# Start-up reorder: split weight-load semaphores, PE warm-up transposes, K and V projections moved to the idle `st` and `opv` PSUM banks with ScalarE sharing the copies, layer-norm steps interleaved into the schedule

A Trainium2 kernel in raw Bass, reviewed for correctness before it was run.

## The reference

~~~python
import numpy as np
import jax
import jax.numpy as jnp
def _softmax(x, axis=-1):
    return jax.nn.softmax(x, axis=axis)
def _gelu(x):
    return jax.nn.gelu(x, approximate=True)
def _silu(x):
    return jax.nn.silu(x)
def _sigmoid(x):
    return jax.nn.sigmoid(x)
def _layernorm(x, axis=-1, eps=1e-05):
    m = jnp.mean(x, axis=axis, keepdims=True)
    v = jnp.var(x, axis=axis, keepdims=True)
    return (x - m) / jnp.sqrt(v + eps)
def _scatter_add(tgt, idx, src, axis=0):
    return tgt.at[idx].add(src)
def _segment_sum(src, seg, n):
    return jax.ops.segment_sum(src, seg, n)
kernel_name = 'mk_xattn_ffn_d1_seqx_r8_1e18ba'
def setup_inputs(seed: int=0):
    np.random.seed(seed)
    _w = jnp.asarray
    def _rec_inputs():
        import jax
        import jax.numpy as jnp
        _rk = jax.random.key(seed)
        x = 7.22e-05 + 1 * jax.random.normal(jax.random.fold_in(_rk, 1), (4, 512, 128), jnp.float32)
        _lenS = 512 - jax.random.randint(jax.random.fold_in(_rk, 7), (4,), 0, max(1, 512 // 4) + 1, jnp.int32)
        _lenS2 = 77 - jax.random.randint(jax.random.fold_in(_rk, 8), (4,), 0, max(1, 77 // 4) + 1, jnp.int32)
        _ctx_768P = jax.random.normal(jax.random.fold_in(_rk, 11), (4, 16, 96), jnp.float32)
        _ctx_768c = jax.random.dirichlet(jax.random.fold_in(_rk, 511), 0.3 * jnp.ones((16,), jnp.float32), (4, 77))
        _ctx_768t = jnp.einsum('bsk,bkd->bsd', _ctx_768c, _ctx_768P)
        _ctx_768t = _ctx_768t * jax.lax.rsqrt(jnp.mean(jnp.square(_ctx_768t)) + 1e-12) * 0.953939
        ctx_768 = -0.000191848 + 0.999787 * (_ctx_768t + 0.3 * jax.random.normal(jax.random.fold_in(_rk, 611), (4, 77, 96), jnp.float32))
        return (x, ctx_768)
    x, ctx_768 = _rec_inputs()
    def _L0_xattn_setup():
        import jax, jax.numpy as jnp
        import numpy as np
        N_HEADS = 16
        key = jax.random.key(seed)
        ks = jax.random.split(key, 8)
        b, l, m = (8, 128, 128)
        d_embed, d_cross = (128, 96)
        s_q = 1.0 / np.sqrt(d_embed)
        s_kv = 1.0 / np.sqrt(d_cross)
        return {'x': jax.random.normal(ks[0], (b, l, d_embed), jnp.float32), 'y': jax.random.normal(ks[1], (b, m, d_cross), jnp.float32), 'Wq': jax.random.normal(ks[2], (d_embed, d_embed), jnp.float32) * s_q, 'bq': jax.random.normal(ks[3], (d_embed,), jnp.float32) * 0.01, 'Wkv': jax.random.normal(ks[4], (2 * d_embed, d_cross), jnp.float32) * s_kv, 'bkv': jax.random.normal(ks[5], (2 * d_embed,), jnp.float32) * 0.01, 'Wo': jax.random.normal(ks[6], (d_embed, d_embed), jnp.float32) * s_q, 'bo': jax.random.normal(ks[7], (d_embed,), jnp.float32) * 0.01}
    _L0_xattn_all = _L0_xattn_setup()
    _L0_xattn_in = {k: v for k, v in _L0_xattn_all.items() if k in ('Wq', 'bq', 'Wkv', 'bkv', 'Wo', 'bo')}
    del _L0_xattn_all
    def _L0_ffn_setup():
        import jax, jax.numpy as jnp
        import numpy as np
        B, S, H = (2, 256, 128)
        E, I, K = (8, 512, 2)
        def _moe_forward(x, gate_w, wg, wu, wd):
            b, s, h = x.shape
            x_flat = x.reshape(-1, h)
            logits = x_flat @ gate_w.T
            top_v, top_i = jax.lax.top_k(logits, K)
            probs = jax.nn.softmax(top_v.astype(jnp.float32), axis=-1).astype(logits.dtype)
            one_hot = jax.nn.one_hot(top_i, E, dtype=probs.dtype)
            combine = jnp.einsum('tk,tke->et', probs, one_hot)
            def body(acc, ws):
                wge, wue, wde, we = ws
                hidden = jax.nn.silu(x_flat @ wge.T) * (x_flat @ wue.T)
                return (acc + we[:, None] * (hidden @ wde.T), None)
            out, _ = jax.lax.scan(body, jnp.zeros_like(x_flat), (wg, wu, wd, combine))
            return out.reshape(b, s, h)
        key = jax.random.key(seed)
        ks = jax.random.split(key, 5)
        scale_h = 1.0 / np.sqrt(H)
        scale_i = 1.0 / np.sqrt(I)
        x = jax.random.normal(ks[0], (B, S, H), dtype=jnp.float32)
        gate_w = jax.random.normal(ks[1], (E, H), dtype=jnp.float32) * scale_h
        wg = jax.random.normal(ks[2], (E, I, H), dtype=jnp.float32) * scale_h
        wu = jax.random.normal(ks[3], (E, I, H), dtype=jnp.float32) * scale_h
        wd = jax.random.normal(ks[4], (E, H, I), dtype=jnp.float32) * scale_i
        return {'x': x, 'gate_w': gate_w, 'wg': wg, 'wu': wu, 'wd': wd}
    _L0_ffn_all = _L0_ffn_setup()
    _L0_ffn_in = {k: v for k, v in _L0_ffn_all.items() if k in ('gate_w', 'wg', 'wu', 'wd')}
    del _L0_ffn_all
    return {'x': x, 'ctx_768': ctx_768, 'L0_xattn_Wq': _L0_xattn_in['Wq'], 'L0_xattn_bq': _L0_xattn_in['bq'], 'L0_xattn_Wkv': _L0_xattn_in['Wkv'], 'L0_xattn_bkv': _L0_xattn_in['bkv'], 'L0_xattn_Wo': _L0_xattn_in['Wo'], 'L0_xattn_bo': _L0_xattn_in['bo'], 'L0_ffn_gate_w': _L0_ffn_in['gate_w'], 'L0_ffn_wg': _L0_ffn_in['wg'], 'L0_ffn_wu': _L0_ffn_in['wu'], 'L0_ffn_wd': _L0_ffn_in['wd']}
def reference(x, ctx_768, L0_xattn_Wq, L0_xattn_bq, L0_xattn_Wkv, L0_xattn_bkv, L0_xattn_Wo, L0_xattn_bo, L0_ffn_gate_w, L0_ffn_wg, L0_ffn_wu, L0_ffn_wd):
    import jax
    import jax.numpy as jnp
    def _L0_xattn_ref(x, y, Wq, bq, Wkv, bkv, Wo, bo):
        import jax, jax.numpy as jnp
        import numpy as np
        N_HEADS = 16
        b, l, d = x.shape
        m = y.shape[1]
        h = N_HEADS
        dh = d // h
        q = (jnp.einsum('bld,ed->ble', x, Wq) + bq).reshape(b, l, h, dh)
        kv = (jnp.einsum('bmc,ec->bme', y, Wkv) + bkv).reshape(b, m, h, 2 * dh)
        k, v = (kv[..., :dh], kv[..., dh:])
        scale = 1.0 / jnp.sqrt(jnp.asarray(dh, x.dtype))
        att = jax.nn.softmax(jnp.einsum('blhd,bmhd->blmh', q, k) * scale, axis=2)
        out = jnp.einsum('blmh,bmhd->blhd', att, v).reshape(b, l, d)
        return jnp.einsum('bld,ed->ble', out, Wo) + bo
    def _L0_ffn_ref(x, gate_w, wg, wu, wd):
        import jax, jax.numpy as jnp
        import numpy as np
        B, S, H = (2, 256, 128)
        E, I, K = (8, 512, 2)
        def _moe_forward(x, gate_w, wg, wu, wd):
            b, s, h = x.shape
            x_flat = x.reshape(-1, h)
            logits = x_flat @ gate_w.T
            top_v, top_i = jax.lax.top_k(logits, K)
            probs = jax.nn.softmax(top_v.astype(jnp.float32), axis=-1).astype(logits.dtype)
            one_hot = jax.nn.one_hot(top_i, E, dtype=probs.dtype)
            combine = jnp.einsum('tk,tke->et', probs, one_hot)
            def body(acc, ws):
                wge, wue, wde, we = ws
                hidden = jax.nn.silu(x_flat @ wge.T) * (x_flat @ wue.T)
                return (acc + we[:, None] * (hidden @ wde.T), None)
            out, _ = jax.lax.scan(body, jnp.zeros_like(x_flat), (wg, wu, wd, combine))
            return out.reshape(b, s, h)
        return _moe_forward(x, gate_w, wg, wu, wd)
    x = x + _L0_xattn_ref(_layernorm(x, axis=-1), ctx_768, L0_xattn_Wq, L0_xattn_bq, L0_xattn_Wkv, L0_xattn_bkv, L0_xattn_Wo, L0_xattn_bo)
    x = x + _L0_ffn_ref(_layernorm(x, axis=-1), L0_ffn_gate_w, L0_ffn_wg, L0_ffn_wu, L0_ffn_wd)
    return x
_drawn_inputs = setup_inputs
def setup_inputs(seed=0):
    import zlib
    import numpy as np
    out = dict(_drawn_inputs(seed))
    spreads = {}
    factors = {'L0_xattn_bq': 4.011}
    for name, (base, spread) in spreads.items():
        noise = np.random.default_rng([zlib.crc32(name.encode()), seed]).standard_normal(out[name].shape)
        drawn = base * np.exp(spread * noise) if base else spread * noise
        out[name] = jnp.asarray(drawn.astype(out[name].dtype))
    for name, factor in factors.items():
        out[name] = (out[name] * factor).astype(out[name].dtype)
    return out
~~~

## The kernel before

This version passed the check below.

Parts that the change does not touch are left out, as marked.

~~~python
from contextlib import ExitStack
import concourse.bass as bass
from concourse import mybir
ALU = mybir.AluOpType
ACT = mybir.ActivationFunctionType
F32 = mybir.dt.float32
F32R = mybir.dt.float32r
BF16 = mybir.dt.bfloat16
U32 = mybir.dt.uint32
X = mybir.AxisListType.X
P = 128
B, L, D = 4, 512, 128
LT = L // P
NT = B * LT
M, C = 77, 96
H, DH = 16, 8
G = 4
QD = H // G
E, I, TOPK = 8, 512, 2
IC = I // P
EPS = 1e-5
SCALE = float(DH) ** -0.5
ROW_HI, ROW_LO, ROW_KLO, ROW_MAX = 0, 8, 16, 24
SPAN = B * L + P
TILES = B * L * TOPK // P + E - 1
DUMMY = TILES - B * L * TOPK // P
ROWW = D + 2
RET = B * L * TOPK
LAST = TILES - 1
def xattn_moe(nc, x, ctxT, wq, bq, wk, wv, wo, bo, gateT, wgu, wd, low, out):
    xg = nc.dram_tensor("xg", (E * SPAN + DUMMY * P, ROWW), F32, kind="Internal").ap()
    yr = nc.dram_tensor("yr", (RET + P, D), F32, kind="Internal").ap()
    with ExitStack() as ctx:
        def sb(name, shape, dt=F32):
            return ctx.enter_context(nc.sbuf_tensor(name, shape, dt))
        def sem(name):
            return ctx.enter_context(nc.semaphore(name))
        tok = sb("tok", [P, 3, B, LT, D])
        xa, xn, xb = tok[:, 0], tok[:, 1], tok[:, 2]
# ... lines 40 to 71 left out
        ER = 4
# ... lines 73 to 119 left out
        ysb = tok[:, 2, 0, 0:2]
        meta = sb("meta", [P, TILES, 2])
        sg, hid, hT = qt, osb, xnT
        ridx = sb("ridx", [P, 2], U32)
        work = [ctx.enter_context(nc.psum_tensor(f"work{n}", [P, 512], F32)) for n in range(3)]
        opv = ctx.enter_context(nc.psum_tensor("opv", [P, 512], F32))
        st = ctx.enter_context(nc.psum_tensor("st", [P, G, 512], F32))
        hT_bank = [opv, work[2]]
        s_x = [sem(f"s_xin{b}") for b in range(B)]
        s_wkv = sem("s_wkv"); s_wqo = sem("s_wqo"); s_moew = sem("s_moew")
        s_id = sem("s_id"); s_cst = sem("s_cst"); s_pool = sem("s_pool")
        s_dve = sem("s_dve")
        s_stat1 = sem("s_stat1"); s_rstd1 = sem("s_rstd1"); s_xn = sem("s_xn"); s_xb = sem("s_xb")
        s_kps = sem("s_kps"); s_ksr = sem("s_ksr"); s_ks = sem("s_ks"); s_kz = sem("s_kz")
        s_vps = sem("s_vps"); s_vp = sem("s_vp")
        s_xT = sem("s_xT"); s_xnT = sem("s_xnT")
        s_q = sem("s_q"); s_qt = sem("s_qt"); s_qs = sem("s_qs")
        s_l = sem("s_l"); s_mx = sem("s_mx"); s_nt = sem("s_nt"); s_nmp = sem("s_nmp"); s_nm = sem("s_nm")
        s_nmd = [sem(f"s_nmd{n}") for n in range(2)]
        s_s = sem("s_s"); s_e = sem("s_e"); s_pv = sem("s_pv"); s_osb = sem("s_osb")
        s_ot = sem("s_ot"); s_an = sem("s_an"); s_at = sem("s_at"); s_anT = sem("s_anT")
        s_wo = sem("s_wo"); s_x2 = sem("s_x2"); s_stat2 = sem("s_stat2"); s_rstd2 = sem("s_rstd2")
        s_xs = sem("s_xs"); s_xs1 = sem("s_xs1"); s_x2t = sem("s_x2t"); s_x2T = sem("s_x2T")
# ... lines 143 to 151 left out
        s_ret = [sem(f"s_ret{n}") for n in range(2)]
        s_yb = [sem(f"s_yb{n}") for n in range(B)]
        s_fin = sem("s_fin")
        PAIRS, EARLY = H // 2, 3
        def to_scores(b):
            return ([("X", b)] + [("Q", b, i) for i in range(QD)] +
                    [("R", b, lt, i) for lt in range(LT) for i in range(QD)] + [("T", b)])
        def from_values(b):
            return [[("O", b, 0)], [("O", b, 1)], [("A", b)], [("W", b)], [], [("Y", b)], [("G", b)], [("K", b)]]
        steps = [("KP", i) for i in range(QD)] + [("VP", b) for b in range(B)]
        steps += to_scores(0)
        queue = []
        for n in range(B * PAIRS + 1):
            b, j = divmod(n, PAIRS)
            if n < B * PAIRS:
                steps.append(("S", b, j))
            if n == 0 or (n + EARLY) % PAIRS == 0:
                nxt = (n + EARLY) // PAIRS + 1
                if nxt < B:
                    queue += to_scores(nxt)
            steps += queue[:3]
            queue = queue[3:]
            if n:
                steps.append(("V", (n - 1) // PAIRS, (n - 1) % PAIRS))
            if b and n < B * PAIRS:
                steps += from_values(b - 1)[j]
        steps += sum(from_values(B - 1), [])
        reader = {"KP": (s_ksr, lambda i: i + 1), "VP": (s_vp, lambda b: b + 1),
                  "X": (s_xnT, lambda b: b + 1), "Q": (s_qt, lambda b, i: QD * b + i + 1),
                  "R": (s_mx, lambda b, lt, i: NT * b + QD * lt + i + 1), "T": (s_nm, lambda b: b + 1),
                  "O": (s_an, lambda b, h: 2 * b + h + 1), "A": (s_anT, lambda b: b + 1),
                  "W": (s_x2, lambda b: b + 1), "Y": (s_x2T, lambda b: b + 1),
                  "G": (s_lg, lambda b: b + 1), "K": (s_pos, lambda b: b + 1)}
        uses = [s for s in steps if s[0] in reader]
        turn = {s: n for n, s in enumerate(uses)}
        def claim(eng, s):
            n = turn[s]
            if n >= 3:
# ... lines 190 to 192 left out
        FIRST, STOP = 4, LAST
        assert (STOP - FIRST) % 2 == 0
        def pipeline(eng, step):
            for t in range(-1, FIRST):
                step(t, t)
            with eng.Fori(0, (STOP - FIRST) // 2) as i:
                for c in range(2):
                    step(2 * i + FIRST + c, FIRST + c)
            for t in range(STOP, LAST + 3):
                step(t, t)
        def at_least(eng, s, value):
            if not isinstance(value, int) or value > 0:
                eng.wait_ge(s, value)
        block = ctx.enter_context(nc.Block())
        @block.sync
        def _(sp):
            for dst, src in ((ctxT_s, ctxT), (wk_s, wk), (wv_s, wv), (low_rows, low)):
                sp.dma_start(dst[:], src).then_inc(s_wkv, 16)
            for b in range(B):
                sp.dma_start(xa[:, b], x[b].rearrange("(t p) d -> p t d", p=P)).then_inc(s_x[b], 16)
            for dst, src in ((wq_s, wq), (bq_s, bq), (wo_s, wo), (bo_s, bo), (gateT_s, gateT)):
                sp.dma_start(dst[:], src).then_inc(s_wqo, 16)
            for e in range(E):
                sp.dma_start(wgu_s[:, e, :], wgu[e]).then_inc(s_moew, 16)
                sp.dma_start(wd_s[:, e, :], wd[e]).then_inc(s_moew, 16)
            sp.wait_ge(s_pad, 1)
            sp.dma_start(xg[E * SPAN:E * SPAN + P * DUMMY, :].rearrange("(n p) w -> p n w", p=P),
                         padrow[:, None, :].to_broadcast([P, DUMMY, ROWW])).then_inc(s_padw, 16)
            for b in range(B):
                sp.wait_ge(s_nm, b + 1)
                for n in range(2):
                    sp.dma_start(qs[ROW_MAX + n:P:32, b % 2, :, :].bitcast(F32),
                                 nmT[H * n:H * n + H, b % 2, :].bitcast(F32)).then_inc(s_nmd[b % 2], 16)
            sp.wait_ge(s_tab, 1)
            for e in range(0, E, 2):
                at = sp.value_load(pad_at[0:1, e:e + 1], min_val=e * SPAN, max_val=e * SPAN + B * L)
                sp.dma_start(xg[bass.ds(at, P), :], padrow[:]).then_inc(s_padw, 16)
            sp.wait_ge(s_padw, 16 * (E + 1))
            sp.wait_ge(s_disp, 16 * NT * TOPK)
            blocks = xg.rearrange("(n p) w -> n p w", p=P)
            def load(t, c):
                blk = sp.value_load(tile_block[0:1, bass.ds(t, 1)], min_val=0, max_val=E * SPAN // P + DUMMY - 1)
                at_least(sp, s_t, t - 1)
# ... lines 236 to 244 left out
            for n in range(2):
                sp.wait_ge(s_ret[n], 16 * ((TILES + 1 - n) // 2))
            for b in range(B):
                sp.dma_start(yb[:, LT * b:LT * b + LT].rearrange("p t k d -> p t (k d)"),
                             yr[TOPK * L * b:TOPK * L * (b + 1), :].rearrange("(t p k) d -> p t (k d)", p=P, k=TOPK)).then_inc(s_yb[b], 16)
            for b in range(B):
                sp.wait_ge(s_fin, 2 * b + 2)
                sp.dma_start(out[b].rearrange("(t p) d -> p t d", p=P), x2[:, b]).then_inc(s_out, 16)
            sp.wait_ge(s_out, 16 * B)
        @block.gpsimd
        def _(pool):
            pool.memset(ident[:], 0.0).then_inc(s_pool, 1)
            pool.memset(before[:], 1.0).then_inc(s_pool, 1)
            pool.memset(ks[:].rearrange("p a b c d -> p (a b c d)").bitcast(F32), 0.0).then_inc(s_kz, 1)
            pool.memset(negpow[:], -0.5).then_inc(s_pool, 1)
            pool.wait_ge(s_pool, 3)
            done = 3
            pool.affine_select(out=ident[:], in_=ident[:], compare_op=ALU.not_equal, fill=1.0, base=0,
                               pattern=[[-1, P]], channel_multiplier=1).then_inc(s_id, 1)
            pool.affine_select(out=before[:], in_=before[:], compare_op=ALU.is_gt, fill=0.0, base=0,
                               pattern=[[1, P]], channel_multiplier=-1).then_inc(s_cst, 1)
            pool.memset(ones[:], 1.0).then_inc(s_cst, 1)
            pool.memset(vp[:], 0.0).then_inc(s_cst, 1)
            pool.iota(lane[:], [[1, E]], base=0, channel_multiplier=0,
                      allow_small_or_imprecise_dtypes=True).then_inc(s_cst, 1)
            pool.iota(head[:], [[SPAN, E]], base=0, channel_multiplier=0,
                      allow_small_or_imprecise_dtypes=True).then_inc(s_cst, 1)
            pool.iota(ret_row[:], [[TOPK * P, NT], [1, TOPK]], base=0, channel_multiplier=TOPK,
                      allow_small_or_imprecise_dtypes=True).then_inc(s_cst, 1)
            pool.memset(padrow[:], 0.0).then_inc(s_pool, 1)
            done += 1
            pool.wait_ge(s_pool, done)
            pool.iota(padrow[:, D + 1:D + 2], [[0, 1]], base=RET, channel_multiplier=1,
                      allow_small_or_imprecise_dtypes=True).then_inc(s_pad, 1)
            pool.iota(base[:], [[SPAN, E]], base=0, channel_multiplier=0,
                      allow_small_or_imprecise_dtypes=True).then_inc(s_cst, 1)
            pool.iota(steps128[:], [[P, NT]], base=0, channel_multiplier=0,
                      allow_small_or_imprecise_dtypes=True).then_inc(s_cst, 1)
            pool.iota(tile_no[:], [[1, TILES]], base=0, channel_multiplier=0,
                      allow_small_or_imprecise_dtypes=True).then_inc(s_cst, 1)
            pool.memset(one8[:], 1.0).then_inc(s_cst, 1)
            for b in range(B):
                pool.wait_ge(s_stat1, b + 1)
                pool.tensor_scalar(ve1[:, b], mv1[:, b, :, 1], EPS, None, ALU.add).then_inc(s_pool, 1)
                done += 1
                pool.wait_ge(s_pool, done)
                pool.tensor_tensor(rstd1[:, b], ve1[:, b], negpow[:], ALU.pow).then_inc(s_rstd1, 1)
            pool.wait_ge(s_wqo, 16 * 5)
            for b in range(B):
                pool.tensor_tensor(xb[:, b], xa[:, b], bo_s[:, None, :].to_broadcast([P, LT, D]), ALU.add).then_inc(s_xb, 1)
            for b in range(B):
                pool.wait_ge(s_stat2, b + 1)
                pool.tensor_scalar(ve2[:], mv2[:, :, 1], EPS, None, ALU.add).then_inc(s_pool, 1)
                done += 1
                pool.wait_ge(s_pool, done)
                if b:
                    pool.wait_ge(s_xs, b)
                pool.tensor_tensor(rstd2[:], ve2[:], negpow[:], ALU.pow).then_inc(s_rstd2, 1)
                pool.wait_ge(s_xs, b + 1)
                pool.tensor_copy(xs[:, LT * b:LT * b + LT, 1, 0:D], xs[:, LT * b:LT * b + LT, 0, 0:D]).then_inc(s_pool, 1)
                done += 1
                pool.wait_ge(s_pool, done)
                pool.wait_ge(s_prob, b + 1)
                pool.wait_ge(s_row, b + 1)
                for t in range(LT * b, LT * b + LT):
                    for k in range(TOPK):
                        pool.indirect_dma_start(out=xg, out_offset=bass.IndirectOffsetOnAxis(ap=row[:, t, k:k + 1], axis=0),
                                                in_=xs[:, t, k, :], in_offset=None).then_inc(s_disp, 16)
            last_row = pool.to_reg(RET - 1)
            def step(t, c):
                if c >= 2:
                    pool.wait_ge(s_y, t - 1)
                    pool.nop(nofuse=True)
                    pool.indirect_dma_start(out=yr, out_offset=bass.IndirectOffsetOnAxis(ap=ridx[:, c % 2:c % 2 + 1], axis=0),
                                            in_=ysb[:, c % 2, :], in_offset=None,
                                            bounds_check=last_row, oob_is_err=False).then_inc(s_ret[c % 2], 16)
            pipeline(pool, step)
        @block.tensor
        def _(pe):
            pe.wait_ge(s_id, 1)
            for s in steps:
                kind = s[0]
                b = s[1]
                if kind in reader:
                    w = claim(pe, s)
                if kind == "KP":
                    i = s[1]
                    pe.wait_ge(s_wkv, 64)
                    nc.tensor.matmul(w[:, 0:B * M], wk_s[:, i, :], ctxT_s[:], start=True, stop=True).then_inc(s_kps, 1)
                elif kind == "VP":
                    nc.tensor.matmul(w[0:M, 0:D], ctxT_s[:, M * b:M * b + M], wv_s[:], start=True, stop=True).then_inc(s_vps, 1)
                elif kind == "X":
                    pe.wait_ge(s_xn, b + 1)
                    for t in range(LT):
                        last = nc.tensor.transpose(w[:, P * t:P * t + P], xn[:, b, t, :], ident[:])
                    last.then_inc(s_xT, 1)
                elif kind == "Q":
                    i = s[2]
                    pe.wait_ge(s_xnT, b + 1)
                    pe.wait_ge(s_wqo, 16 * 5)
                    nc.tensor.matmul(w[:], wq_s[:, i, :], xnT[:, b % 2, :], start=True, stop=True).then_inc(s_q, 1)
                elif kind == "R":
                    lt, i = s[2], s[3]
                    pe.wait_ge(s_qs, QD * b + i + 1)
                    pe.wait_ge(s_ks, QD * G)
                    nc.tensor.matmul(w[:, 0:G * M], qs[:, b % 2, i, P * lt:P * lt + P],
                                     ks[:, i, b].rearrange("p g m -> p (g m)"), start=True, stop=True).then_inc(s_l, 1)
                elif kind == "T":
                    pe.wait_ge(s_nmp, b + 1)
                    for t in range(LT):
                        last = nc.tensor.transpose(w[0:2 * H, P * t:P * t + P],
                                                   nmp[:, b % 2, t].bitcast(F32).rearrange("p a h -> p (a h)"), ident[:])
                    last.then_inc(s_nt, 1)
                elif kind == "S":
                    n = PAIRS * b + s[2]
                    i = s[2] // 2
                    pe.wait_ge(s_nmd[b % 2], 32 * (b // 2 + 1))
                    if n >= 2:
                        pe.wait_ge(s_e, n - 1)
                    for g in range(2 * (n % 2), 2 * (n % 2) + 2):
                        last = nc.tensor.matmul(st[0:M, g, :], ks[:, i, b, g, :], qs[:, b % 2, i, :], start=True, stop=True)
                    last.then_inc(s_s, 1)
                elif kind == "V":
                    n = PAIRS * b + s[2]
                    i = s[2] // 2
                    pe.wait_ge(s_vp, B)
                    if s[2] % (PAIRS // 2) == 0 and n:
                        pe.wait_ge(s_osb, n // (PAIRS // 2))
                    pe.wait_ge(s_e, n + 1)
                    for g in range(2 * (n % 2), 2 * (n % 2) + 2):
                        last = nc.tensor.matmul(opv[32 * g:32 * g + 32, :], vp[:, b, i // 2, i % 2, g, :],
                                                ex[:, n % ER, g % 2, :], start=(i % 2 == 0), stop=(i % 2 == 1),
                                                tile_position=(0, 32 * g))
                    last.then_inc(s_pv, 1)
                elif kind == "O":
                    hf = s[2]
                    pe.wait_ge(s_osb, 2 * b + hf + 1)
                    for t in range(LT):
                        last = nc.tensor.transpose(w[:, P * t:P * t + P], osb[:, hf, P * t:P * t + P], ident[:])
                    last.then_inc(s_ot, 1)
                elif kind == "A":
                    pe.wait_ge(s_an, 2 * (b + 1))
                    for t in range(LT):
                        last = nc.tensor.transpose(w[:, P * t:P * t + P],
                                                   an[:, t].rearrange("p a b d -> p (a b d)"), ident[:])
                    last.then_inc(s_at, 1)
                elif kind == "W":
                    pe.wait_ge(s_anT, b + 1)
                    for t in range(LT):
                        last = nc.tensor.matmul(w[:, P * t:P * t + P], anT[:, P * t:P * t + P], wo_s[:], start=True, stop=True)
                    last.then_inc(s_wo, 1)
                elif kind == "Y":
                    pe.wait_ge(s_xs, b + 1)
                    for t in range(LT):
                        last = nc.tensor.transpose(w[:, P * t:P * t + P], xs[:, LT * b + t, 0, 0:D], ident[:])
                    last.then_inc(s_x2t, 1)
                elif kind == "G":
                    pe.wait_ge(s_x2T, b + 1)
                    for t in range(LT):
                        last = nc.tensor.matmul(w[:, E * t:E * t + E], x2T[:, P * t:P * t + P], gateT_s[:], start=True, stop=True)
                    last.then_inc(s_g, 1)
                elif kind == "K":
                    pe.wait_ge(s_chosen, b + 1)
                    pe.wait_ge(s_cst, 10)
                    nc.tensor.matmul(w[:, 0:LT * E], before[:], chosen[:].rearrange("p t e -> p (t e)"), start=True, stop=False)
                    for t in range(LT - 1):
                        nc.tensor.matmul(w[:, E * (t + 1):LT * E], ones[:],
                                         chosen[:, t:t + 1, :].to_broadcast([P, LT - 1 - t, E]),
                                         start=False, stop=(t == LT - 2))
                    for t in range(LT):
                        last = nc.tensor.matmul(w[:, LT * E:LT * E + E], ones[:], chosen[:, t, :],
                                                start=(t == 0), stop=(t == LT - 1))
                    last.then_inc(s_rk, 1)
            pe.wait_ge(s_e, PAIRS * B)
            pe.wait_ge(s_osb, 2 * B)
            pe.wait_ge(s_pos, B)
            pe.wait_ge(s_moew, 16 * 2 * E)
            pe.wait_ge(s_tab, 1)
            def step(t, c):
                if 0 <= c <= LAST:
                    e = pe.value_load(tile_expert[0:1, bass.ds(t, 1)], min_val=0, max_val=E - 1)
# ... lines 426 to 428 left out
                    for n, done in ((0, s_gate), (1, s_up)):
                        nc.tensor.matmul(st[:, 2 * n + c % 2, :], eT[:, c % 2, :],
                                         wgu_s[:, bass.ds(e, 1), I * n:I * n + I].rearrange("p a n -> p (a n)"),
                                         start=True, stop=True).then_inc(done, 1)
                if c + 1 <= LAST:
                    pe.wait_ge(s_ld[(c + 1) % 2], 8 * (t + 1 - (c + 1) % 2) + 16)
                    at_least(pe, s_eT, t + 1)
                    nc.tensor.transpose(work[0][:, 0:P], xt[:, (c + 1) % 2, 0:D], ident[:]).then_inc(s_t, 1)
                if 1 <= c <= LAST + 1:
                    pe.wait_ge(s_hid, t)
                    at_least(pe, s_hT, t - 2)
                    for n in range(IC):
                        last = nc.tensor.transpose(hT_bank[(c + 1) % 2][:, P * n:P * n + P], hid[:, (c + 1) % 2, P * n:P * n + P], ident[:])
                    last.then_inc(s_h, 1)
                if c >= 2:
                    e = pe.value_load(tile_expert[0:1, bass.ds(t - 2, 1)], min_val=0, max_val=E - 1)
                    pe.wait_ge(s_hT, t - 1)
                    at_least(pe, s_y, t - 2)
                    for n in range(IC):
                        last = nc.tensor.matmul(work[1][:, 0:D], hT[:, c % 2, P * n:P * n + P],
                                                wd_s[:, bass.ds(e, 1), D * n:D * n + D].rearrange("p a n -> p (a n)"),
                                                start=(n == 0), stop=(n == IC - 1))
                    last.then_inc(s_d, 1)
            pipeline(pe, step)
        @block.scalar
        def _(act):
            for s in steps:
                kind = s[0]
                b = s[1]
                w = work[turn[s] % 3] if s in turn else None
                if kind == "X":
                    act.wait_ge(s_xT, b + 1)
                    if b >= 2:
                        act.wait_ge(s_q, QD * (b - 1))
                    nc.scalar.copy(xnT[:, b % 2, :], w[:]).then_inc(s_xnT, 1)
                elif kind == "T":
                    act.wait_ge(s_nt, b + 1)
                    if b >= 2:
                        act.wait_ge(s_nmd[b % 2], 32 * (b // 2))
                    nc.scalar.copy(nmT[:, b % 2, :], w[0:2 * H, :]).then_inc(s_nm, 1)
                elif kind == "Q":
                    i = s[2]
                    n = QD * b + i
                    act.wait_ge(s_q, n + 1)
                    if n >= 2:
                        act.wait_ge(s_qs, n - 1)
                    nc.scalar.activation(qr[:, n % 2, :], w[:], ACT.Identity, bias=bq_s[:, i:i + 1])
                    nc.scalar.activation(qt[:, n % 2, :], w[:], ACT.Identity, bias=bq_s[:, i:i + 1]).then_inc(s_qt, 1)
                elif kind == "S":
                    n = PAIRS * b + s[2]
                    act.wait_ge(s_s, n + 1)
                    if n >= ER:
                        act.wait_ge(s_pv, n - ER + 1)
                    nc.scalar.activation(ex[:, n % ER], st[0:M, 2 * (n % 2):2 * (n % 2) + 2, :], ACT.Exp, scale=SCALE).then_inc(s_e, 1)
                elif kind == "V" and s[2] % (PAIRS // 2) == PAIRS // 2 - 1:
                    hf = s[2] // (PAIRS // 2)
                    act.wait_ge(s_pv, PAIRS * b + s[2] + 1)
                    if b:
                        act.wait_ge(s_ot, 2 * (b - 1) + hf + 1)
                    nc.scalar.copy(osb[:, hf, :], opv[:]).then_inc(s_osb, 1)
                elif kind == "A":
                    act.wait_ge(s_at, b + 1)
                    if b:
                        act.wait_ge(s_wo, b)
                    nc.scalar.copy(anT[:], w[:]).then_inc(s_anT, 1)
                elif kind == "Y":
                    act.wait_ge(s_x2t, b + 1)
                    if b:
                        act.wait_ge(s_g, b)
                    nc.scalar.copy(x2T[:], w[:]).then_inc(s_x2T, 1)
                elif kind == "G":
                    act.wait_ge(s_gap, b + 1)
                    nc.scalar.activation(gexp[:], gap[:], ACT.Exp).then_inc(s_gexp, 1)
            act.wait_ge(s_pad, 1)
            nc.scalar.activation(warm[:], padrow[:, 0:1], ACT.Silu).then_inc(s_warm, 1)
            act.wait_ge(s_tab, 1)
            for e in range(1, E, 2):
                at = act.value_load(pad_at[0:1, e:e + 1], min_val=e * SPAN, max_val=e * SPAN + B * L)
                act.dma_start(xg[bass.ds(at, P), :], padrow[:]).then_inc(s_padw, 16)
            def step(t, c):
                if 0 <= c <= LAST:
                    act.wait_ge(s_gate, t + 1)
                    at_least(act, s_hid, t - 1)
                    nc.scalar.activation(sg[:, c % 2, :], st[:, c % 2, :], ACT.Silu).then_inc(s_silu, 1)
                if c + 1 <= LAST:
                    act.wait_ge(s_t, t + 2)
                    at_least(act, s_up, t)
                    nc.scalar.copy(eT[:, (c + 1) % 2, :], work[0][:, 0:P]).then_inc(s_eT, 1)
                if 1 <= c <= LAST + 1:
                    act.wait_ge(s_h, t)
                    at_least(act, s_d, t - 2)
                    nc.scalar.copy(hT[:, (c + 1) % 2, :], hT_bank[(c + 1) % 2][:]).then_inc(s_hT, 1)
            pipeline(act, step)
        @block.vector
        def _(dve):
            chain = [0]
            def link(ins):
                chain[0] += 1
                ins.then_inc(s_dve, 1)
                dve.wait_ge(s_dve, chain[0])
            V = nc.vector
            def stats1(b):
                dve.wait_ge(s_x[b], 16)
                for t in range(LT):
                    ins = V.bn_stats(stat[:, t, :], xa[:, b, t, :])
                link(ins)
                for t in range(LT):
                    ins = V.bn_aggr(mv1[:, b, t, :], stat[:, t, :])
                ins.then_inc(s_stat1, 1)
                dve.wait_ge(s_stat1, b + 1)
            def norm1(b):
                dve.wait_ge(s_rstd1, b + 1)
                for t in range(LT):
                    ins = V.tensor_scalar(xn[:, b, t, :], xa[:, b, t, :], mv1[:, b, t, 0:1], rstd1[:, b, t:t + 1],
                                          ALU.subtract, ALU.mult)
                ins.then_inc(s_xn, 1)
            stats1(0)
            stats1(1)
            norm1(0)
            for s in steps:
                kind = s[0]
                b = s[1]
                w = work[turn[s] % 3] if s in turn else None
                if kind == "KP":
                    i = s[1]
                    dve.wait_ge(s_kps, i + 1)
                    if i == 0:
                        dve.wait_ge(s_kz, 1)
                        dve.wait_ge(s_wkv, 64)
                    link(V.tensor_copy(kr[:, i, :], w[:, 0:B * M]))
                    V.scalar_tensor_tensor(kr[:, i, :], kr[:, i, :].bitcast(F32), k_lo, w[:, 0:B * M],
                                           ALU.mult, ALU.add).then_inc(s_ksr, 1)
                    dve.wait_ge(s_ksr, i + 1)
                    for g in range(G):
                        r = slice(32 * g, 32 * g + 32)
                        V.tensor_copy(ks[r, i, :, g, :], kr[r, i, :].bitcast(F32).rearrange("p (b m) -> p b m", b=B)).then_inc(s_ks, 1)
                elif kind == "VP":
                    dve.wait_ge(s_vps, b + 1)
                    if b == 0:
                        dve.wait_ge(s_cst, 10)
                    for hf in range(2):
                        for j in range(2):
                            i = 2 * hf + j
                            V.tensor_copy(vp[:, b, hf, j, :, 16 * j:16 * j + DH],
                                          w[0:M, 32 * i:32 * i + 32].rearrange("m (g d) -> m g d", g=G))
                    for j in range(2):
                        ins = V.memset(vp[:, b, :, j, :, 16 * j + DH:16 * j + DH + 1], 1.0)
                    ins.then_inc(s_vp, 1)
                    if b < B - 2:
                        stats1(b + 2)
                    if b < B - 1:
                        norm1(b + 1)
                elif kind == "Q":
                    n = QD * b + s[2]
                    dve.wait_ge(s_qt, n + 1)
                    if b >= 2:
                        dve.wait_ge(s_s, PAIRS * (b - 2) + 2 * s[2] + 2)
                    V.scalar_tensor_tensor(qs[:, b % 2, s[2], :], qr[:, n % 2, :].bitcast(F32), q_lo,
                                           qt[:, n % 2, :], ALU.mult, ALU.add).then_inc(s_qs, 1)
                elif kind == "R":
                    lt, i = s[2], s[3]
                    n = NT * b + QD * lt + i
                    dve.wait_ge(s_l, n + 1)
                    V.tensor_reduce(nmx[:, b % 2, lt, :, i], w[:, 0:G * M].rearrange("p (g m) -> p g m", g=G),
                                    X, ALU.max, negate=True).then_inc(s_mx, 1)
                elif kind == "T":
                    m = nmx[:, b % 2].rearrange("p t g i -> p t (g i)")
# ... lines 596 to 598 left out
                elif kind == "O":
                    hf = s[2]
                    dve.wait_ge(s_ot, 2 * b + hf + 1)
                    if b and hf == 0:
                        dve.wait_ge(s_at, b)
                    o = w[:].rearrange("p (t h c) -> p t h c", t=LT, h=2 * G)
                    link(V.reciprocal(rd[:, hf], o[:, :, :, DH]))
                    V.tensor_tensor(an[:, :, hf], o[:, :, :, 0:DH],
                                    rd[:, hf][:, :, :, None].to_broadcast([P, LT, 2 * G, DH]), ALU.mult).then_inc(s_an, 1)
                elif kind == "W":
                    dve.wait_ge(s_wo, b + 1)
                    dve.wait_ge(s_xb, b + 1)
                    V.tensor_tensor(x2[:, b], w[:].rearrange("p (t d) -> p t d", t=LT), xb[:, b], ALU.add).then_inc(s_x2, 1)
                    dve.wait_ge(s_x2, b + 1)
                    for t in range(LT):
                        ins = V.bn_stats(stat2[:, t, :], x2[:, b, t, :])
                    link(ins)
                    for t in range(LT):
                        ins = V.bn_aggr(mv2[:, t, :], stat2[:, t, :])
                    ins.then_inc(s_stat2, 1)
                elif kind == "Y":
                    dve.wait_ge(s_rstd2, b + 1)
                    dve.wait_ge(s_stat2, b + 1)
                    for t in range(LT):
                        ins = V.tensor_scalar(xs[:, LT * b + t, 0, 0:D], x2[:, b, t, :], mv2[:, t, 0:1], rstd2[:, t:t + 1],
                                              ALU.subtract, ALU.mult)
                    ins.then_inc(s_xs, 1)
                elif kind == "G":
                    dve.wait_ge(s_g, b + 1)
                    V.tensor_copy(lg[:], w[:, 0:LT * E].rearrange("p (t e) -> p t e", t=LT)).then_inc(s_lg, 1)
                    dve.wait_ge(s_lg, b + 1)
                    for t in range(LT):
                        ins = V.max(top[:, t, :], lg[:, t, :])
                    link(ins)
                    if b:
                        dve.wait_ge(s_gexp, b)
                    V.tensor_tensor(gap[:], top[:, :, 1], top[:, :, 0], ALU.subtract).then_inc(s_gap, 1)
                    for t in range(LT):
                        ins = V.max_index(topi[:, t, :], top[:, t, :], lg[:, t, :])
# ... lines 638 to 642 left out
                    link(ins)
                    V.tensor_tensor(chosen[:], pick[:, 0], pick[:, 1], ALU.add).then_inc(s_chosen, 1)
                    dve.wait_ge(s_gexp, b + 1)
                    link(V.tensor_scalar(gden[:], gexp[:], 1.0, None, ALU.add))
# ... lines 647 to 650 left out
                elif kind == "K":
                    tb = slice(LT * b, LT * b + LT)
                    dve.wait_ge(s_rk, b + 1)
                    link(V.tensor_tensor(pos[:], w[:, 0:LT * E].rearrange("p (t e) -> p t e", t=LT),
                                         head[:, None, :].to_broadcast([P, LT, E]), ALU.add))
                    V.tensor_tensor(head[:], head[:], w[:, LT * E:LT * E + E], ALU.add).then_inc(s_pos, 1)
                    for k in range(TOPK):
                        ins = V.tensor_tensor(posk[:, k], pick[:, k], pos[:], ALU.mult)
# ... lines 659 to 675 left out
            V.tensor_scalar(tile_expert[:], expf[:], float(E - 1), None, ALU.min)
            V.tensor_tensor(tile_block[:], blkf[:], tile_no[:], ALU.add).then_inc(s_tab, 1)
            def step(t, c):
                if 0 <= c <= LAST:
                    dve.wait_ge(s_silu, t + 1)
                    dve.wait_ge(s_up, t + 1)
                    at_least(dve, s_h, t - 1)
                    V.tensor_tensor(hid[:, c % 2, :], st[:, 2 + c % 2, :], sg[:, c % 2, :], ALU.mult).then_inc(s_hid, 1)
                if c + 1 <= LAST:
                    dve.wait_ge(s_ld[(c + 1) % 2], 8 * (t + 1 - (c + 1) % 2) + 16)
# ... lines 686 to 738 left out
def kernel(**inputs):
# ... lines 740 to 743 left out
    args = {n: nc.dram_tensor(n + "_dram", a.shape, F32, kind="ExternalInput").ap() for n, a in arrays.items()}
    out = nc.dram_tensor("out_dram", (B, L, D), F32, kind="ExternalOutput").ap()
# ... lines 746 to 749 left out
~~~

## The change

The change shortens the head of the kernel. Loads are reordered and split over `s_wk`, `s_wq` and `s_wvo`, so the K projection and the first layer norm start as soon as their own operands land. A run of dummy transposes warms TensorE. K and V projections leave the rotating `work` banks for `st` and `opv`, and ScalarE takes the first K copy, half of the block-diagonal `ks` copies and all `vp` copies. Layer-norm statistics and normalisation become schedule steps `M` and `N`, placed just ahead of the batch that needs them.

~~~diff
--- before.py
+++ after.py
@@ -26,8 +26,9 @@
 DUMMY = TILES - B * L * TOPK // P
 ROWW = D + 2
 RET = B * L * TOPK
 LAST = TILES - 1
+WARM = 24
 def xattn_moe(nc, x, ctxT, wq, bq, wk, wv, wo, bo, gateT, wgu, wd, low, out):
     xg = nc.dram_tensor("xg", (E * SPAN + DUMMY * P, ROWW), F32, kind="Internal").ap()
     yr = nc.dram_tensor("yr", (RET + P, D), F32, kind="Internal").ap()
     with ExitStack() as ctx:
@@ -125,13 +126,14 @@
         opv = ctx.enter_context(nc.psum_tensor("opv", [P, 512], F32))
         st = ctx.enter_context(nc.psum_tensor("st", [P, G, 512], F32))
         hT_bank = [opv, work[2]]
         s_x = [sem(f"s_xin{b}") for b in range(B)]
-        s_wkv = sem("s_wkv"); s_wqo = sem("s_wqo"); s_moew = sem("s_moew")
+        s_wk = sem("s_wk"); s_wq = sem("s_wq"); s_wvo = sem("s_wvo"); s_moew = sem("s_moew")
         s_id = sem("s_id"); s_cst = sem("s_cst"); s_pool = sem("s_pool")
         s_dve = sem("s_dve")
         s_stat1 = sem("s_stat1"); s_rstd1 = sem("s_rstd1"); s_xn = sem("s_xn"); s_xb = sem("s_xb")
-        s_kps = sem("s_kps"); s_ksr = sem("s_ksr"); s_ks = sem("s_ks"); s_kz = sem("s_kz")
+        s_kps = sem("s_kps"); s_kr = sem("s_kr"); s_ksr = sem("s_ksr"); s_kz = sem("s_kz")
+        s_ks = sem("s_ks"); s_ks2 = sem("s_ks2")
         s_vps = sem("s_vps"); s_vp = sem("s_vp")
         s_xT = sem("s_xT"); s_xnT = sem("s_xnT")
         s_q = sem("s_q"); s_qt = sem("s_qt"); s_qs = sem("s_qs")
         s_l = sem("s_l"); s_mx = sem("s_mx"); s_nt = sem("s_nt"); s_nmp = sem("s_nmp"); s_nm = sem("s_nm")
@@ -157,10 +159,11 @@
             return ([("X", b)] + [("Q", b, i) for i in range(QD)] +
                     [("R", b, lt, i) for lt in range(LT) for i in range(QD)] + [("T", b)])
         def from_values(b):
             return [[("O", b, 0)], [("O", b, 1)], [("A", b)], [("W", b)], [], [("Y", b)], [("G", b)], [("K", b)]]
-        steps = [("KP", i) for i in range(QD)] + [("VP", b) for b in range(B)]
-        steps += to_scores(0)
+        steps = [("M", 0), ("KP", 0), ("N", 0), ("KP", 1), ("KB", 0), ("KP", 2), ("KB", 1), ("KP", 3), ("KB", 2)]
+        first = to_scores(0)
+        steps += first[:2] + [("KB", 3)] + first[2:9] + [("M", 1)] + first[9:13] + [("N", 1)] + first[13:] + [("VP", 0)]
         queue = []
         for n in range(B * PAIRS + 1):
             b, j = divmod(n, PAIRS)
             if n < B * PAIRS:
@@ -172,13 +175,16 @@
             steps += queue[:3]
             queue = queue[3:]
             if n:
                 steps.append(("V", (n - 1) // PAIRS, (n - 1) % PAIRS))
+            if n < 2 * PAIRS and n % PAIRS == 1:
+                steps.append(("M", n // PAIRS + 2))
+            if n < 2 * PAIRS and n % PAIRS == 3:
+                steps.append(("N", n // PAIRS + 2))
             if b and n < B * PAIRS:
                 steps += from_values(b - 1)[j]
         steps += sum(from_values(B - 1), [])
-        reader = {"KP": (s_ksr, lambda i: i + 1), "VP": (s_vp, lambda b: b + 1),
-                  "X": (s_xnT, lambda b: b + 1), "Q": (s_qt, lambda b, i: QD * b + i + 1),
+        reader = {"X": (s_xnT, lambda b: b + 1), "Q": (s_qt, lambda b, i: QD * b + i + 1),
                   "R": (s_mx, lambda b, lt, i: NT * b + QD * lt + i + 1), "T": (s_nm, lambda b: b + 1),
                   "O": (s_an, lambda b, h: 2 * b + h + 1), "A": (s_anT, lambda b: b + 1),
                   "W": (s_x2, lambda b: b + 1), "Y": (s_x2T, lambda b: b + 1),
                   "G": (s_lg, lambda b: b + 1), "K": (s_pos, lambda b: b + 1)}
@@ -205,14 +211,19 @@
                 eng.wait_ge(s, value)
         block = ctx.enter_context(nc.Block())
         @block.sync
         def _(sp):
-            for dst, src in ((ctxT_s, ctxT), (wk_s, wk), (wv_s, wv), (low_rows, low)):
-                sp.dma_start(dst[:], src).then_inc(s_wkv, 16)
-            for b in range(B):
+            def load_x(b):
                 sp.dma_start(xa[:, b], x[b].rearrange("(t p) d -> p t d", p=P)).then_inc(s_x[b], 16)
-            for dst, src in ((wq_s, wq), (bq_s, bq), (wo_s, wo), (bo_s, bo), (gateT_s, gateT)):
-                sp.dma_start(dst[:], src).then_inc(s_wqo, 16)
+            load_x(0)
+            for dst, src in ((ctxT_s, ctxT), (wk_s, wk), (low_rows, low)):
+                sp.dma_start(dst[:], src).then_inc(s_wk, 16)
+            for dst, src in ((wq_s, wq), (bq_s, bq)):
+                sp.dma_start(dst[:], src).then_inc(s_wq, 16)
+            for b in range(1, B):
+                load_x(b)
+            for dst, src in ((wv_s, wv), (wo_s, wo), (bo_s, bo), (gateT_s, gateT)):
+                sp.dma_start(dst[:], src).then_inc(s_wvo, 16)
             for e in range(E):
                 sp.dma_start(wgu_s[:, e, :], wgu[e]).then_inc(s_moew, 16)
                 sp.dma_start(wd_s[:, e, :], wd[e]).then_inc(s_moew, 16)
             sp.wait_ge(s_pad, 1)
@@ -254,24 +265,34 @@
         @block.gpsimd
         def _(pool):
             pool.memset(ident[:], 0.0).then_inc(s_pool, 1)
             pool.memset(before[:], 1.0).then_inc(s_pool, 1)
-            pool.memset(ks[:].rearrange("p a b c d -> p (a b c d)").bitcast(F32), 0.0).then_inc(s_kz, 1)
-            pool.memset(negpow[:], -0.5).then_inc(s_pool, 1)
-            pool.wait_ge(s_pool, 3)
-            done = 3
+            pool.wait_ge(s_pool, 1)
             pool.affine_select(out=ident[:], in_=ident[:], compare_op=ALU.not_equal, fill=1.0, base=0,
                                pattern=[[-1, P]], channel_multiplier=1).then_inc(s_id, 1)
+            pool.memset(negpow[:], -0.5).then_inc(s_pool, 1)
+            pool.memset(vp[:], 0.0).then_inc(s_pool, 1)
+            done = 4
+            def rstd_1(b):
+                nonlocal done
+                pool.wait_ge(s_stat1, b + 1)
+                pool.tensor_scalar(ve1[:, b], mv1[:, b, :, 1], EPS, None, ALU.add).then_inc(s_pool, 1)
+                done += 1
+                pool.wait_ge(s_pool, done)
+                pool.tensor_tensor(rstd1[:, b], ve1[:, b], negpow[:], ALU.pow).then_inc(s_rstd1, 1)
+            rstd_1(0)
+            for j in range(2):
+                pool.memset(vp[:, :, :, j, :, 16 * j + DH:16 * j + DH + 1], 1.0).then_inc(s_cst, 1)
             pool.affine_select(out=before[:], in_=before[:], compare_op=ALU.is_gt, fill=0.0, base=0,
                                pattern=[[1, P]], channel_multiplier=-1).then_inc(s_cst, 1)
             pool.memset(ones[:], 1.0).then_inc(s_cst, 1)
-            pool.memset(vp[:], 0.0).then_inc(s_cst, 1)
             pool.iota(lane[:], [[1, E]], base=0, channel_multiplier=0,
                       allow_small_or_imprecise_dtypes=True).then_inc(s_cst, 1)
             pool.iota(head[:], [[SPAN, E]], base=0, channel_multiplier=0,
                       allow_small_or_imprecise_dtypes=True).then_inc(s_cst, 1)
             pool.iota(ret_row[:], [[TOPK * P, NT], [1, TOPK]], base=0, channel_multiplier=TOPK,
                       allow_small_or_imprecise_dtypes=True).then_inc(s_cst, 1)
+            rstd_1(1)
             pool.memset(padrow[:], 0.0).then_inc(s_pool, 1)
             done += 1
             pool.wait_ge(s_pool, done)
             pool.iota(padrow[:, D + 1:D + 2], [[0, 1]], base=RET, channel_multiplier=1,
@@ -282,16 +303,13 @@
                       allow_small_or_imprecise_dtypes=True).then_inc(s_cst, 1)
             pool.iota(tile_no[:], [[1, TILES]], base=0, channel_multiplier=0,
                       allow_small_or_imprecise_dtypes=True).then_inc(s_cst, 1)
             pool.memset(one8[:], 1.0).then_inc(s_cst, 1)
+            pool.wait_ge(s_wvo, 16 * 4)
             for b in range(B):
-                pool.wait_ge(s_stat1, b + 1)
-                pool.tensor_scalar(ve1[:, b], mv1[:, b, :, 1], EPS, None, ALU.add).then_inc(s_pool, 1)
-                done += 1
-                pool.wait_ge(s_pool, done)
-                pool.tensor_tensor(rstd1[:, b], ve1[:, b], negpow[:], ALU.pow).then_inc(s_rstd1, 1)
-            pool.wait_ge(s_wqo, 16 * 5)
-            for b in range(B):
+                if b >= 2:
+                    rstd_1(b)
+                pool.wait_ge(s_x[b], 16)
                 pool.tensor_tensor(xb[:, b], xa[:, b], bo_s[:, None, :].to_broadcast([P, LT, D]), ALU.add).then_inc(s_xb, 1)
             for b in range(B):
                 pool.wait_ge(s_stat2, b + 1)
                 pool.tensor_scalar(ve2[:], mv2[:, :, 1], EPS, None, ALU.add).then_inc(s_pool, 1)
@@ -321,33 +339,40 @@
             pipeline(pool, step)
         @block.tensor
         def _(pe):
             pe.wait_ge(s_id, 1)
+            for n in range(WARM):
+                nc.tensor.transpose(work[0][:, 0:P], ident[:], ident[:])
             for s in steps:
                 kind = s[0]
                 b = s[1]
                 if kind in reader:
                     w = claim(pe, s)
                 if kind == "KP":
                     i = s[1]
-                    pe.wait_ge(s_wkv, 64)
-                    nc.tensor.matmul(w[:, 0:B * M], wk_s[:, i, :], ctxT_s[:], start=True, stop=True).then_inc(s_kps, 1)
+                    pe.wait_ge(s_wk, 16 * 3)
+                    nc.tensor.matmul(st[:, i, 0:B * M], wk_s[:, i, :], ctxT_s[:], start=True, stop=True).then_inc(s_kps, 1)
                 elif kind == "VP":
-                    nc.tensor.matmul(w[0:M, 0:D], ctxT_s[:, M * b:M * b + M], wv_s[:], start=True, stop=True).then_inc(s_vps, 1)
+                    pe.wait_ge(s_wvo, 16 * 4)
+                    for n in range(B):
+                        last = nc.tensor.matmul(opv[0:M, D * n:D * n + D], ctxT_s[:, M * n:M * n + M], wv_s[:], start=True, stop=True)
+                    last.then_inc(s_vps, 1)
                 elif kind == "X":
                     pe.wait_ge(s_xn, b + 1)
                     for t in range(LT):
                         last = nc.tensor.transpose(w[:, P * t:P * t + P], xn[:, b, t, :], ident[:])
                     last.then_inc(s_xT, 1)
                 elif kind == "Q":
                     i = s[2]
                     pe.wait_ge(s_xnT, b + 1)
-                    pe.wait_ge(s_wqo, 16 * 5)
+                    pe.wait_ge(s_wq, 16 * 2)
                     nc.tensor.matmul(w[:], wq_s[:, i, :], xnT[:, b % 2, :], start=True, stop=True).then_inc(s_q, 1)
                 elif kind == "R":
                     lt, i = s[2], s[3]
                     pe.wait_ge(s_qs, QD * b + i + 1)
-                    pe.wait_ge(s_ks, QD * G)
+                    if b == 0:
+                        pe.wait_ge(s_ks, 2 * (i + 1))
+                        pe.wait_ge(s_ks2, 2 * (i + 1))
                     nc.tensor.matmul(w[:, 0:G * M], qs[:, b % 2, i, P * lt:P * lt + P],
                                      ks[:, i, b].rearrange("p g m -> p (g m)"), start=True, stop=True).then_inc(s_l, 1)
                 elif kind == "T":
                     pe.wait_ge(s_nmp, b + 1)
@@ -366,9 +391,9 @@
                     last.then_inc(s_s, 1)
                 elif kind == "V":
                     n = PAIRS * b + s[2]
                     i = s[2] // 2
-                    pe.wait_ge(s_vp, B)
+                    pe.wait_ge(s_vp, 1)
                     if s[2] % (PAIRS // 2) == 0 and n:
                         pe.wait_ge(s_osb, n // (PAIRS // 2))
                     pe.wait_ge(s_e, n + 1)
                     for g in range(2 * (n % 2), 2 * (n % 2) + 2):
@@ -404,9 +429,9 @@
                         last = nc.tensor.matmul(w[:, E * t:E * t + E], x2T[:, P * t:P * t + P], gateT_s[:], start=True, stop=True)
                     last.then_inc(s_g, 1)
                 elif kind == "K":
                     pe.wait_ge(s_chosen, b + 1)
-                    pe.wait_ge(s_cst, 10)
+                    pe.wait_ge(s_cst, 11)
                     nc.tensor.matmul(w[:, 0:LT * E], before[:], chosen[:].rearrange("p t e -> p (t e)"), start=True, stop=False)
                     for t in range(LT - 1):
                         nc.tensor.matmul(w[:, E * (t + 1):LT * E], ones[:],
                                          chosen[:, t:t + 1, :].to_broadcast([P, LT - 1 - t, E]),
@@ -455,9 +480,28 @@
             for s in steps:
                 kind = s[0]
                 b = s[1]
                 w = work[turn[s] % 3] if s in turn else None
-                if kind == "X":
+                if kind == "KP":
+                    i = s[1]
+                    act.wait_ge(s_kps, i + 1)
+                    nc.scalar.copy(kr[:, i, :], st[:, i, 0:B * M]).then_inc(s_kr, 1)
+                elif kind == "KB":
+                    i = s[1]
+                    act.wait_ge(s_kz, i + 1)
+                    act.wait_ge(s_ksr, i + 1)
+                    for g in range(2, G):
+                        r = slice(32 * g, 32 * g + 32)
+                        nc.scalar.copy(ks[r, i, :, g, :], kr[r, i, :].bitcast(F32).rearrange("p (b m) -> p b m", b=B)).then_inc(s_ks2, 1)
+                elif kind == "VP":
+                    act.wait_ge(s_vps, 1)
+                    act.wait_ge(s_cst, 2)
+                    for hf in range(2):
+                        for j in range(2):
+                            last = nc.scalar.copy(vp[:, :, hf, j, :, 16 * j:16 * j + DH],
+                                                  opv[0:M, :].rearrange("m (b q g d) -> m b q g d", b=B, q=QD, g=G)[:, :, 2 * hf + j])
+                    last.then_inc(s_vp, 1)
+                elif kind == "X":
                     act.wait_ge(s_xT, b + 1)
                     if b >= 2:
                         act.wait_ge(s_q, QD * (b - 1))
                     nc.scalar.copy(xnT[:, b % 2, :], w[:]).then_inc(s_xnT, 1)
@@ -534,51 +578,38 @@
                 link(ins)
                 for t in range(LT):
                     ins = V.bn_aggr(mv1[:, b, t, :], stat[:, t, :])
                 ins.then_inc(s_stat1, 1)
+            def norm1(b):
                 dve.wait_ge(s_stat1, b + 1)
-            def norm1(b):
                 dve.wait_ge(s_rstd1, b + 1)
                 for t in range(LT):
                     ins = V.tensor_scalar(xn[:, b, t, :], xa[:, b, t, :], mv1[:, b, t, 0:1], rstd1[:, b, t:t + 1],
                                           ALU.subtract, ALU.mult)
                 ins.then_inc(s_xn, 1)
-            stats1(0)
-            stats1(1)
-            norm1(0)
+            for i in range(QD):
+                V.memset(ks[:, i].rearrange("p b c d -> p (b c d)").bitcast(F32), 0.0).then_inc(s_kz, 1)
             for s in steps:
                 kind = s[0]
                 b = s[1]
                 w = work[turn[s] % 3] if s in turn else None
-                if kind == "KP":
+                if kind == "M":
+                    stats1(b)
+                elif kind == "N":
+                    norm1(b)
+                elif kind == "KP":
                     i = s[1]
-                    dve.wait_ge(s_kps, i + 1)
-                    if i == 0:
-                        dve.wait_ge(s_kz, 1)
-                        dve.wait_ge(s_wkv, 64)
-                    link(V.tensor_copy(kr[:, i, :], w[:, 0:B * M]))
-                    V.scalar_tensor_tensor(kr[:, i, :], kr[:, i, :].bitcast(F32), k_lo, w[:, 0:B * M],
+                    dve.wait_ge(s_kr, i + 1)
+                    dve.wait_ge(s_wk, 16 * 3)
+                    V.scalar_tensor_tensor(kr[:, i, :], kr[:, i, :].bitcast(F32), k_lo, st[:, i, 0:B * M],
                                            ALU.mult, ALU.add).then_inc(s_ksr, 1)
+                elif kind == "KB":
+                    i = s[1]
+                    dve.wait_ge(s_kz, i + 1)
                     dve.wait_ge(s_ksr, i + 1)
-                    for g in range(G):
+                    for g in range(2):
                         r = slice(32 * g, 32 * g + 32)
                         V.tensor_copy(ks[r, i, :, g, :], kr[r, i, :].bitcast(F32).rearrange("p (b m) -> p b m", b=B)).then_inc(s_ks, 1)
-                elif kind == "VP":
-                    dve.wait_ge(s_vps, b + 1)
-                    if b == 0:
-                        dve.wait_ge(s_cst, 10)
-                    for hf in range(2):
-                        for j in range(2):
-                            i = 2 * hf + j
-                            V.tensor_copy(vp[:, b, hf, j, :, 16 * j:16 * j + DH],
-                                          w[0:M, 32 * i:32 * i + 32].rearrange("m (g d) -> m g d", g=G))
-                    for j in range(2):
-                        ins = V.memset(vp[:, b, :, j, :, 16 * j + DH:16 * j + DH + 1], 1.0)
-                    ins.then_inc(s_vp, 1)
-                    if b < B - 2:
-                        stats1(b + 2)
-                    if b < B - 1:
-                        norm1(b + 1)
                 elif kind == "Q":
                     n = QD * b + s[2]
                     dve.wait_ge(s_qt, n + 1)
                     if b >= 2:
@@ -624,8 +655,10 @@
                                               ALU.subtract, ALU.mult)
                     ins.then_inc(s_xs, 1)
                 elif kind == "G":
                     dve.wait_ge(s_g, b + 1)
+                    if b == 0:
+                        dve.wait_ge(s_cst, 11)
                     V.tensor_copy(lg[:], w[:, 0:LT * E].rearrange("p (t e) -> p t e", t=LT)).then_inc(s_lg, 1)
                     dve.wait_ge(s_lg, b + 1)
                     for t in range(LT):
                         ins = V.max(top[:, t, :], lg[:, t, :])
~~~

## The check

The check is the build for the chip, then a run in the instruction-level simulator with its race detector on. The run must end, and the outputs must be finite and agree with the reference within bounds. The ways it can end:

A. it passes
B. a data race: two accesses to the same memory (SBUF, PSUM or DRAM) that nothing orders, a PSUM bank conflict among them
C. a semaphore race: a wait that different increments can meet, or an increment or clear that is not ordered with a wait and can change what the wait sees
D. deadlock or hang: instructions wait on each other for ever, whether the build finds the cycle, the simulator stops, or the run times out
E. NaN or inf turns up in an output or on the way
F. wrong values: finite, but they differ from the reference by more than the check allows
G. a read of memory that was never written or still holds another tile's data, or an access out of bounds
H. the build refuses the kernel: no space, an operand or instruction that the hardware rules do not allow, or a check of the builder such as low-precision accumulation
I. the chip stops the program with an error

## The review, before the run

**Load semaphores.** `s_wk` gets 3 DMAs (wait 48), `s_wq` 2 (32) and `s_wvo` 4 (64); every wait asks for the full count.
- DVE waits on `s_wk` before using `k_lo`, which also covers `q_lo`.
- `bq_s` reaches ScalarE through PE's `s_wq` wait and then `s_q`.
- `wo_s` and `gateT_s` are covered by PE's `s_wvo` wait in `VP`, earlier in PE order than `W` and `G`.
- Pool waits on `s_wvo` and on `s_x[b]` before `xb`.

**Pool counts.** `s_pool` gets ident, before, negpow and vp, so `done = 4` is right.
- `rstd_1(0)` waits for 5. The zero fill of `vp` and the memset of `before` are therefore finished before the ones columns and the `before` affine_select.
- The early `pool.wait_ge(s_pool, 1)` relies on in-order completion on one engine. The passing version relied on the same with `s_xb`.
- `s_cst` counts 2 ones memsets, before, ones, lane, head, ret_row, base, steps128, tile_no and one8, which is 11. Both full waits say 11, and ScalarE's wait for 2 is exactly the two ones memsets.
- DVE's constants wait moved from `VP` to `G` of batch 0, before the first visible use of `head` and the other constants.

**`st` as K scratch.** PE writes bank i, ScalarE copies it to `kr` (`s_kr`), then DVE reads the same bank (`s_ksr`), so two readers never share a bank unordered.
- Reuse by `S` is ordered. PE's `R` waits reach `s_ks` and `s_ks2` of 8, and each copy follows `s_ksr`.
- The `kr` in-place update is guarded by `s_kr`; both `KB` halves wait on `s_ksr`.

**`ks`.** DVE zeroes each i (`s_kz`), and both engines wait `s_kz >= i + 1`. DVE writes groups 0 and 1 and ScalarE groups 2 and 3, on disjoint partitions. Each adds 2 per i, matching `2 * (i + 1)`. Waiting only for `b == 0` suffices because PE is in order.

**`opv` as V scratch.** Four 128-column matmuls fill one bank, each `start=True, stop=True`. Clearing written bits does no harm because nothing accumulates across them.
- ScalarE's rearrange gives column 128b + 32(2hf+j) + 8g + d, identical to the old slices.
- The copy has three free dimensions on each side.
- `V` waits `s_vp >= 1`, the last of ScalarE's four in-order copies, before overwriting `opv`.

**Rotating banks.** `KP` and `VP` left `reader`, so `turn` shifts. PE, ScalarE and DVE all derive `w` from it. The first uses are X0, Q0 and Q1. The warm-up transposes write only `work[0]`, on PE itself, before X0; nothing reads them. The MoE entry waits free all three banks whatever the rotation.

**Layer-norm steps.** M2 is at n=1, N2 at n=3, M3 at n=9 and N3 at n=11.
- X1 is at n=0 after N1, X2 falls at n=7 and X3 at n=14, so each normalisation comes first.
- The self-wait moved from `stats1` to `norm1`, but every M(b+1) follows N(b), so `stat` is not overwritten while bn_aggr reads it.

**Deadlock.** `rstd_1(0)` needs only M0, and `rstd_1(1)` needs M1 after four R steps. Neither needs anything from SyncE behind `s_pad`.
- `rstd_1(3)` needs M3 (n=9). Y(0) needs `s_rstd2` at n=13, and Pool reaches it in time.
- In the KP/KB interleave, each ScalarE KB(i) waits for a DVE KP(i) that depends only on an earlier ScalarE copy.

**Numerics.** The first K rounding moves to ScalarE with the same output tensor; `qr` is already rounded there. The arithmetic is otherwise unchanged.

**Least trusted.** The overlapped `kr`/`ks` hand-off between ScalarE and DVE, together with buffer aliases in the omitted allocations that might have leaned on the old order. The visible aliases (`ysb`, `sg`, `hid`, `hT`) are only used in the MoE phase, far behind these accesses. The five-dimensional Pool memset of the ones columns is a smaller doubt: its batch and half dimensions merge and its last dimension is 1.

Chances: A 0.88, B 0.04, C 0.01, D 0.02, E 0.005, F 0.015, G 0.01, H 0.015, I 0.005.

Forecast: A

## The result

The version passed the check.

## Why

The run passed. No earlier try and no run with a part left out is shown, so what follows rests on the code and its counts. Every broken variant below is not run.

**K scratch in `st`.** PE fills bank i. ScalarE copies it to `kr` with `.then_inc(s_kr, 1)`. DVE waits `dve.wait_ge(s_kr, i + 1)`, reads the same bank, updates `kr` in place and raises `s_ksr`. The two readers of a bank are therefore ordered. Both `KB` halves wait `s_ksr >= i + 1`. DVE then writes groups 0 and 1, and ScalarE writes groups 2 and 3, on other partitions. Each half adds 2 per i, so `2 * (i + 1)` is exact for `s_ks` and `s_ks2`. R with i = 3 waits for 8 on both, so every K read of `st` is over before the first `S` writes there. Without ScalarE's `s_ksr` wait, its copy and DVE's in-place update of `kr` would be unordered.

**V scratch in `opv`.** PE raises `s_vps` once, after four matmuls. ScalarE raises `s_vp` once, on the last of four copies in order. PE waits `pe.wait_ge(s_vp, 1)` before `V` overwrites `opv`. Keeping the old `pe.wait_ge(s_vp, B)` would wait for 4 where only 1 ever comes, and PE would hang.

**`vp` fills.** The zero fill raises `s_pool`. `rstd_1(0)` waits for 5, which takes in all four memsets, and only then come the two ones memsets. ScalarE's `act.wait_ge(s_cst, 2)` counts those two, so it also implies the zero fill. The zero fill would be ordered even without that wait, through `s_rstd1`, `s_xn` and `s_xT`, because ScalarE's `X` of batch 0 stands before its `VP`. What the wait adds is a direct order on the ones columns, which PE reads in `V` after `s_vp`.

**Constants.** `s_cst` now receives 11 increments, and both full waits say 11. DVE's wait used to sit in `VP`, whose DVE branch is gone; it now sits in `G` of batch 0. Had it vanished with the branch, DVE's use of `head` in `K` would have had no direct wait on Pool's iota.

**Pool's place for `padrow`.** SyncE reaches `sp.wait_ge(s_pad, 1)` before its loop that raises `s_nmd`, and PE's first `S` waits on `s_nmd`. Pool raises `s_pad` after `rstd_1(1)`, which needs `M` for batch 1. That step follows four R steps and precedes every `S`, so the chain ends.

Had `rstd_1(2)` stood before the `padrow` iota, it would have closed a cycle. In schedule order `S(0, 0)` comes first, then `Q(1, 0)`, then `M` for batch 2. PE would wait at `S(0, 0)` for SyncE, SyncE for Pool's `s_pad`, and Pool for `s_stat1` of 3. DVE could not supply that, because it would stand at `Q(1, 0)`, which PE reaches only after `S(0, 0)`.

**Layer-norm order.** `M` and `N` for batches 2 and 3 are at n = 1, 3 and 9, 11. Three queue steps per n put X for batch 2 at n = 7 and for batch 3 at n = 14. `norm1` carries the `s_stat1` self-wait, and each `M` follows the previous `N`, so `stat` is not overwritten under `bn_aggr`.

**Rotation.** All engines derive `w` from the same `turn`, so removing `KP` and `VP` from `reader` shifts all of them together. The warm-up writes only `work[0]`, on PE, ahead of X of batch 0.

The evidence does not settle how much time is saved, nor which single wait the pass hangs on. The omitted allocations cannot be read for aliases; only the pass speaks for them.

## On a chip

The pass says nothing about speed, and the Trainium skill's page "TensorE: Matmul & The Clock Gate" states that transposes do not count as busy in the same way for the clock gate, so whether the `WARM` transposes bring the array to full clock is open. The `st` and `opv` hand-offs rest on the waits in the code, which order different engines' accesses to a bank; no chip run is shown.

## The review in hindsight

The forecast of A was right. What decided it was recounting each new semaphore (3, 2 and 4 loads, 11 constants, one `s_vp`, 8 of `s_ks` and of `s_ks2`) and placing `M`, `N` and `X` by n. The deadlock paragraph also named the dependency that mattered, that neither early `rstd_1` call needs anything behind `s_pad`.

One step was too short. "each ScalarE KB(i) waits for a DVE KP(i) that depends only on an earlier ScalarE copy" leaves out that DVE runs `N` of batch 0 before `KP` for i = 1. DVE's `KP` for i = 1, 2 and 3 therefore also stands behind Pool's `rstd_1(0)`. That chain ends, because `rstd_1(0)` needs only `M` of batch 0, which the same paragraph states, so the conclusion holds.

The least-trusted place was named fairly: the visible half of it was closed by the `s_kr` and `s_ksr` waits, and the rest concerned omitted allocations.

## What to carry to other kernels

When a change moves work to another engine or merges several steps into one, recount each semaphore's increments against every wait, and check where the waits in a deleted branch went. When scratch data goes into a PSUM bank that a later phase uses, follow the last reader's semaphore to the first new writer. When work moves earlier in one engine's queue, look at what that engine signals afterwards, and check that nothing it now waits for sits behind that signal.
